# A change to a kernel

A Trainium2 kernel in raw Bass. Each change is traced through the code before it is run; then its result is given, and at the end why.

## The inputs

From the reference program:

~~~python
kernel_name = 'mk_lm_tower_d1_tok_ids1024_r4_69df43'
~~~

The reference program's inputs, by name, type and shape:

~~~text
x: int32 [32, 512]
L0_tok_W: float32 [256, 50257]
L0_attn_Win_f: float32 [1024, 256]
L0_attn_convw_f: float32 [512, 4]
L0_attn_convb_f: float32 [512]
L0_attn_Wx_f: float32 [80, 512]
L0_attn_Wdt_f: float32 [512, 16]
L0_attn_bdt_f: float32 [512]
L0_attn_Alog_f: float32 [512, 32]
L0_attn_Dp_f: float32 [512]
L0_attn_Wout_f: float32 [256, 512]
L0_attn_ln_g_f: float32 [256]
L0_attn_ln_b_f: float32 [256]
L0_attn_Win_b: float32 [1024, 256]
L0_attn_convw_b: float32 [512, 4]
L0_attn_convb_b: float32 [512]
L0_attn_Wx_b: float32 [80, 512]
L0_attn_Wdt_b: float32 [512, 16]
L0_attn_bdt_b: float32 [512]
L0_attn_Alog_b: float32 [512, 32]
L0_attn_Dp_b: float32 [512]
L0_attn_Wout_b: float32 [256, 512]
L0_attn_ln_g_b: float32 [256]
L0_attn_ln_b_b: float32 [256]
L0_attn_Wfuse: float32 [256, 512]
L0_attn_bfuse: float32 [256]
L0_ffn_ln1_weight: float32 [256]
L0_ffn_ln1_bias: float32 [256]
L0_ffn_ln2_weight: float32 [256]
L0_ffn_ln2_bias: float32 [256]
L0_ffn_qkv_weight: float32 [384, 256]
L0_ffn_proj_weight: float32 [256, 256]
L0_ffn_router_weight: float32 [256, 8]
L0_ffn_moe_w1: float32 [8, 256, 512]
L0_ffn_moe_w2: float32 [8, 512, 256]
~~~

## The kernel

This version passes the check below. Parts that the changes do not touch are left out, as marked.

~~~python
import numpy as np
from contextlib import ExitStack
import concourse.bass as bass
from concourse import mybir
F32 = mybir.dt.float32
F32R = mybir.dt.float32r
BF16 = mybir.dt.bfloat16
I32 = mybir.dt.int32
U32 = mybir.dt.uint32
ALU = mybir.AluOpType
ACT = mybir.ActivationFunctionType
AX_X = mybir.AxisListType.X
P = 128
# ... lines 14 to 22 left out
SEQ = 512
# ... lines 24 to 32 left out
def mamba_stage(nc, tok_ids, table, w, h1_dram):
    ctx = ExitStack()
    with ctx:
        def sb(name, shape, dt=F32):
            return ctx.enter_context(nc.sbuf_tensor(name, shape, dt))
        def sem(name):
            return ctx.enter_context(nc.semaphore(name))
# ... lines 40 to 101 left out
        names = """c_tab cv xl_ok ld_w ld_ids prep_a prep_w prep_v idc_ok gath st_ok lnv_ok lnr_ok xn_ok xt_ps xt_ok h0_ok
          u_ps a_ok z_ps z_ok uc_ok xd_ps xd_ok bc_ok bcast xd_st dt_ps v_ok vc_ok y_ok l_ok w_ok g_ok
          d0_ok dt_ok dtu_ok tp_ok da_ok h_ok hc_ok q_ok q2_ok yv_ok yz_ok xm_ok qd_ps gt_ok ct_ok cnt_ps
          fl_ok s_ps o_ps fo_ok sq_ok ss_ps rv_ok rr_ok f_ps fin_ok h1_st gt2 e_bc e_da e_tp e_h e_hc e_y""".split()
        S = {n: sem("m_" + n) for n in names}
# ... lines 107 to 251 left out
        def _(act):
# ... lines 253 to 259 left out
            for d in range(DIRS):
                act.activation(amat[d][:], amat[d][:], ACT.Copy, scale=-1.0).then_inc(S["prep_a"], 1)
            act.wait_ge(S["prep_a"], 3 * DIRS)
            def row_var(t):
# ... lines 264 to 266 left out
                act.activation(r2[:], pss[:, 0:TT], ACT.Identity, bias=eps[:], scale=1.0 / DM).then_inc(S["rv_ok"], 1)
            def xt_copy(s):
                for k in range(KD):
                    act.wait_ge(S["xt_ps"], KD * s + k + 1)
                    act.activation(xt[0][:, k, :], pj[k][:], ACT.Copy).then_inc(S["xt_ok"], 1)
            def last_tap_and_bias(t, d):
                tap = TAPS - 1
                for m in range(MD):
# ... lines 275 to 278 left out
                    act.activation(uc[d][:, m, :], pj[m][:], ACT.Identity, bias=convb[d][:, m:m + 1],
                                   scale=convw[d][:, m, tap:tap + 1]).then_inc(S["a_ok"], 1)
# ... lines 281 to 290 left out
            def xd_copy(t, d):
# ... lines 292 to 294 left out
                act.activation(xd[d][0:NX, :], px[0:NX, :], ACT.Copy).then_inc(S["xd_ok"], 1)
# ... lines 296 to 308 left out
            def softplus_exp(t):
                for m in range(MD):
# ... lines 311 to 313 left out
                    act.activation(y[:, m, :], lg[:, m, :], ACT.Exp, scale=-1.0).then_inc(S["y_ok"], 1)
# ... lines 315 to 318 left out
            def decays(t, d):
                for m in range(MD):
                    act.wait_ge(S["dt_ok"], NP * t + m // 2 + 1)
                    act.activation(y[:, m, :], v[:, m, :], ACT.Exp, scale=amat[d][:, m, 0:1]).then_inc(S["da_ok"], 1)
            def project_copies(t):
                for k in range(KD):
# ... lines 325 to 328 left out
                    act.activation(fo[:, k, :], po[k][:], ACT.Copy).then_inc(S["fo_ok"], 1)
            def more_states(t, d):
                wait_apart(act, S["fl_ok"], 3 * t + 3)
                go = act.value_load(live[0:1, d:d + 1], min_val=0, max_val=1)
                with act.If(go > 0):
                    with act.Fori(1, NS) as n:
                        c = act.snap(act_count)
                        for m in range(MD):
                            act.wait_ge(S["e_h"], c * MD + m + 1)
                            act.wait_ge(S["h_ok"], MD * t + m + 1)
                            act.activation(y[:, m, :], v[:, m, :], ACT.Exp, scale=amat[d][:, m, bass.ds(n, 1)]
# ... lines 340 to 386 left out
        def _(pe):
            mm = nc.tensor.matmul
# ... lines 389 to 391 left out
            for d in range(DIRS):
                for k in range(KD):
                    mm(po[0][:, 0:DM], fo[:, 0, (d * KD + k) * P:(d * KD + k + 1) * P], wfus[d][:, k, :],
                       start=(d == 0 and k == 0), stop=False)
            mm(po[0][:, 0:DM], ones[0:1, :], bfus[:], start=False, stop=True).then_inc(S["ct_ok"], 1)
# ... lines 397 to 405 left out
            def in_proj(t, d, half, tiles):
                ps = ("u_ps", "z_ps")[half]
                for m in tiles:
# ... lines 409 to 414 left out
                    for k in range(KD):
                        for n, (wp, xp) in enumerate(PARTS):
                            i = mm(pj[m][:], win[d][wp][:, k, c:c + P], xt[xp][:, k, :],
                                   start=(k == 0 and n == 0), stop=(k == KD - 1 and n == 2))
                    i.then_inc(S[ps], 1)
            def x_dbl(t, d):
                if not (isinstance(t, int) and t == 0):
                    pe.wait_ge(S["fl_ok"], 3 * t)
                for m in range(MD):
                    pe.wait_ge(S["uc_ok"], MD * t + m + 1)
                    i = mm(px[0:NX, :], wx[d][:, m, :], uc[d][:, m, :], start=(m == 0), stop=(m == MD - 1))
                i.then_inc(S["xd_ps"], 1)
            def dt_proj(t, d):
                pe.wait_ge(S["xd_ok"], t + 1)
                for m in range(MD):
                    pe.wait_ge(S["z_ok"], MD * t + m + 1)
                    mm(pj[m][:], wdt[d][2 * NS:NX, m * P:(m + 1) * P], xd_rows(d), start=True, stop=True
                       ).then_inc(S["dt_ps"], 1)
            def dead_sums(t, d):
                pe.wait_ge(S["xm_ok"], t + 1)
                for m in range(MD):
                    i = mm(px[:, m:m + 1], wdta[d][2 * NS:NX, m * P:(m + 1) * P], xmax[2 * NS:NX, :],
                           start=True, stop=True)
                i.then_inc(S["qd_ps"], 1)
            def dead_count(t):
                pe.wait_ge(S["gt_ok"], 2 * t + 2)
                mm(px[:, 8:8 + MD], ones[:], dgt[:], start=True, stop=True).then_inc(S["cnt_ps"], 1)
            def state_sum(t):
# ... lines 443 to 447 left out
                mm(pss[:], smask0[:], bcp[:], start=True, stop=True).then_inc(S["s_ps"], 1)
            def out_proj(t, d):
                for k in range(KD):
                    if k == 0 and not (isinstance(t, int) and t == 0):
                        pe.wait_ge(S["fin_ok"], TT * t)
                    for m in range(MD):
                        pe.wait_ge(S["yz_ok"], NP * t + m // 2 + 1)
                        i = mm(po[k][:], wout[d][:, m, k * P:(k + 1) * P], yz[:, m, :],
                               start=(m == 0), stop=(m == MD - 1))
                    i.then_inc(S["o_ps"], 1)
            def row_squares(t, last=False):
# ... lines 459 to 461 left out
                for j in range(TT):
                    for k in range(KD):
                        i = mm(pss[:, j:j + 1], sq[:, k, j * P:(j + 1) * P], ones[:, 0:1],
                               start=(k == 0), stop=(k == KD - 1))
                i.then_inc(S["ss_ps"], 1)
            def fusion(t, d):
                pe.wait_ge(S["fo_ok"], KD * (t + 1))
                for h in range(2):
                    for jj in range(2):
                        j = 2 * h + jj
                        for k in range(KD):
                            i = mm(po[h][:, jj * DM:(jj + 1) * DM], fo[:, k, j * P:(j + 1) * P], wfus[d][:, k, :],
# ... lines 474 to 508 left out
        def _(dve):
# ... lines 510 to 562 left out
            def conv(t, d):
                for pair, n in ((0, 0), (0, 1), (0, 2), (1, 0), (1, 1), (1, 2)):
                    tap = TAPS - 2 - n
                    late, early = slice(n + 1, SEQ), slice(0, SEQ - n - 1)
                    to, of = (late, early) if d == 0 else (early, late)
                    for m in (2 * pair, 2 * pair + 1):
                        if n == 0:
                            dve.wait_ge(S["a_ok"], MD * t + m + 1)
                        else:
                            dve.wait_ge(S["cv"], PAD * MD * t + 6 * pair + 2 * (n - 1) + m % 2 + 1)
                        stt(uc[d][:, m, to], pj[m][:, of], convw[d][:, m, tap:tap + 1], uc[d][:, m, to],
                            ALU.mult, ALU.add).then_inc(S["cv"], 1)
            def bc_product(t, d):
                dve.wait_ge(S["xd_ok"], t + 1)
                if not (isinstance(t, int) and t == 0):
                    dve.wait_ge(S["s_ps"], t)
# ... lines 579 to 595 left out
            def pairs():
                return [(h, slice(2 * h, 2 * h + 2)) for h in range(NP)]
            def over_pair(row):
                return row.unsqueeze(1).to_broadcast([P, 2, SEQ])
            def softplus(t):
                for h, mm in pairs():
                    dve.wait_ge(S["y_ok"], MD * t + 2 * h + 2)
                    ts(wk[:, mm, :], y[:, mm, :], 1.0, None, ALU.add).then_inc(S["w_ok"], 1)
                for h, mm in pairs():
                    dve.wait_ge(S["w_ok"], NP * t + h + 1)
                    dve.wait_ge(S["l_ok"], MD * t + 2 * h + 2)
                    stt(wk[:, mm, :], wk[:, mm, :], 1.0, lg[:, mm, :], ALU.subtract, ALU.subtract
                        ).then_inc(S["g_ok"], 1)
                for h, mm in pairs():
                    dve.wait_ge(S["g_ok"], NP * t + h + 1)
                    tt(wk[:, mm, :], y[:, mm, :], wk[:, mm, :], ALU.subtract).then_inc(S["d0_ok"], 1)
                for h, mm in pairs():
                    dve.wait_ge(S["d0_ok"], NP * t + h + 1)
                    stt(v[:, mm, :], v[:, mm, :], 0.0, wk[:, mm, :], ALU.max, ALU.add).then_inc(S["dt_ok"], 1)
            def scan(t, d):
                step = slice(None) if d == 0 else slice(None, None, -1)
# ... lines 617 to 621 left out
            def dead_part(t, d):
                dve.wait_ge(S["s_ps"], t + 1)
                dve.wait_ge(S["fl_ok"], 3 * t + 2)
                for h, mm in pairs():
                    stt(qq[:, mm, :], over_pair(pss[:]), dall[:], v[:, mm, :], ALU.mult, ALU.mult
# ... lines 627 to 631 left out
            def outputs(t, d):
                for h, mm in pairs():
                    dve.wait_ge(S["h_ok"], MD * t + 2 * h + 2)
                    tt(tp[:, mm, :], tp[:, mm, :], over_pair(bb[d][:, 1, :]), ALU.mult).then_inc(S["hc_ok"], 1)
            def more_states(t, d):
                wait_apart(dve, S["fl_ok"], 3 * t + 3)
                go = dve.value_load(live[0:1, d:d + 1], min_val=0, max_val=1)
                step = slice(None) if d == 0 else slice(None, None, -1)
                with dve.If(go > 0):
                    with dve.Fori(1, NS) as n:
# ... lines 642 to 645 left out
                        for m in range(MD):
                            at = MD * c + m + 1
                            dve.wait_ge(S["e_y"], at)
                            tt(eh, wk[:, m, :], bb[1 - d][:, 0, :], ALU.mult).then_inc(S["e_tp"], 1)
                            dve.wait_ge(S["e_tp"], at)
                            dve.wait_ge(S["e_da"], at)
                            nc.vector.tensor_tensor_scan(sq[:, 0, step], y[:, m, step], sq[:, 0, step], 0.0, ALU.mult, ALU.add
                                                         ).then_inc(S["e_h"], 1)
                            dve.wait_ge(S["e_h"], at + 1)
                            tt(eh, eh, bb[1 - d][:, 1, :], ALU.mult).then_inc(S["e_hc"], 1)
                            dve.wait_ge(S["e_hc"], at)
                            dve.wait_ge(S["q2_ok"], MD * (t + 1))
                            tt(qq[:, m, :], qq[:, m, :], eh, ALU.add).then_inc(S["e_y"], 1)
                        dve.reg_add(dve_count, dve_count, 1)
                    wait_apart(dve, S["e_y"], dve.snap(dve_count) * MD + 1)
                with dve.Else():
                    dve.nop()
            def sums(t):
                for h, mm in pairs():
                    dve.wait_ge(S["hc_ok"], NP * t + h + 1)
                    dve.wait_ge(S["q2_ok"], MD * t + 2 * h + 2)
                    tt(tp[:, mm, :], tp[:, mm, :], qq[:, mm, :], ALU.add).then_inc(S["yv_ok"], 1)
            def gate(t, d):
                if not (isinstance(t, int) and t == 0):
                    dve.wait_ge(S["o_ps"], KD * t)
                dve.wait_ge(S["z_ok"], MD * (t + 1))
                for h, mm in pairs():
                    dve.wait_ge(S["yv_ok"], NP * t + h + 1)
                    tt(yz[:, mm, :], tp[:, mm, :], zs[d][:, mm, :], ALU.mult).then_inc(S["yz_ok"], 1)
            def finish(t, d, s_of):
                dve.wait_ge(S["rr_ok"], t + 1)
                if d == 0:
                    dve.wait_ge(S["h0_ok"], s_of + 1)
                elif not (isinstance(s_of, int) and s_of == 0):
                    dve.wait_ge(S["h1_st"], 16 * s_of)
                if d == 1:
                    dve.wait_ge(S["fin_ok"], TT * t)
                for j in range(TT):
                    dve.wait_ge(S["f_ps"], 2 * t + j // 2 + 1)
                    src = h0c[:, bass.ds(s_of % 2, 1), j, :].squeeze(1)
                    dst = src if d == 0 else h1o[:, j, :]
                    stt(dst, po[j // 2][:, (j % 2) * DM:(j % 2 + 1) * DM], r3[:, j:j + 1], src,
                        ALU.mult, ALU.add).then_inc(S["fin_ok"], 1)
            dve_count = dve.alloc_register("dve_states")
            dve.reg_mov(dve_count, 0)
            dve.nop().then_inc(S["e_h"], 1)
            dve.nop().then_inc(S["e_y"], 1)
            ln_stats(0)
            ln_apply(0)
            xt_low(0)
            conv(0, 0)
            bc_product(0, 0)
            dead_test(0, 0)
            dead_mask(0, 0)
            softplus(0)
            def slots(s, first):
                for d in range(DIRS):
                    t = 2 * s + d
                    conv(t + 1, 1 - d)
                    if d == 0:
                        ln_stats(s + 1)
                    dead_part(t, d)
                    if d == 0:
                        ln_apply(s + 1)
                    scan(t, d)
                    bc_product(t + 1, 1 - d)
                    more_states(t, d)
                    outputs(t, d)
                    if d == 0:
                        xt_low(s + 1)
                    sums(t)
                    gate(t, d)
                    dead_test(t + 1, 1 - d)
                    if not (first and d == 0):
                        finish(t - 1, 1 - d, s - 1 if d == 0 else s)
                    dead_mask(t + 1, 1 - d)
                    softplus(t + 1)
            slots(0, True)
            with dve.Fori(1, NSEQ) as s:
                slots(s, False)
            finish(2 * NSEQ - 1, 1, NSEQ - 1)
NCH = 32
BB = 16
NG = 4
NQ = 4
# ... lines 731 to 740 stand in the diff
PAIR = 512
X_ROWS = NSEQ * SEQ + PAIR
XW = DM + 4
TOKEN, FIRST, AHEAD, SECOND = DM, DM + 1, DM + 2, DM + 3
PICKS = 14
ROUTES = 27
TABLES = 8 + 2 * NQ + 2 + 2 * NE + NQ
NT = NSEQ * SEQ // P
MASKED = -3.0e38
def attention_stage(nc, w, h1_dram, out, xd_dram, both_all):
    ctx = ExitStack()
    with ctx:
        def sb(name, shape, dt=F32):
            return ctx.enter_context(nc.sbuf_tensor(name, shape, dt))
        wq = sb("a_wq", [P, KD, QT, P])
        wp = sb("a_wp", [P, 2, DM])
        wr = sb("a_wr", [P, KD, NE])
        lnw = sb("a_lnw", [P, 2, KD])
        lnb = sb("a_lnb", [P, 2, KD])
        ident = sb("a_ident", [P, P])
        cmask = sb("a_cmask", [P, S_A])
        vmask = sb("a_vmask", [P, NG * HD])
        gmask = sb("a_gmask", [GD, NG])
        nh = sb("a_nh", [P, TT])
        h1 = sb("a_h1", [P, TT, DM])
        stats = sb("a_stats", [P, TT, 6])
        mv = sb("a_mv", [P, TT, 2])
        ve = sb("a_ve", [P, 2, TT])
        rs1 = sb("a_rs1", [P, 2, TT])
        mean = sb("a_mean", [P, (NCH + 2) * TT])
# ... lines 771 to 778 stand in the diff
        mx = sb("a_mx", [P, BB, NG])
        sm = sb("a_sm", [P, BB, NG])
        rs = sb("a_rs", [P, BB, NG])
        pt = sb("a_pt", [P, BB, P])
        ao = sb("a_ao", [P, 2, SEQ])
        hb = sb("a_hb", [P, TT, DM])
        fi = sb("a_fi", [P, TT, DM])
        hh = sb("a_hh", [P, TT, DM])
        bs = sb("a_bs", [P, TT, DM])
        st2 = sb("a_st2", [P, TT, 6])
        mv2 = sb("a_mv2", [P, TT, 2])
        ve2 = sb("a_ve2", [P, TT])
        rr2 = sb("a_rr2", [P, TT])
        x2 = sb("a_x2", [P, TT, DM])
        x2t = sb("a_x2t", [P, KD, SEQ])
        lgc = sb("a_lgc", [P, TT, NE])
        expert = sb("a_expert", [P, NE])
        seen = sb("a_seen", [P, NE])
        ones = sb("a_ones", [P, P], BF16)
        before = sb("a_before", [P, P], BF16)
        top = sb("a_top", [P, TOP, TT])
        pick = [sb(f"a_pick{k}", [P, TT]) for k in range(TOP)]
        gap = sb("a_gap", [P, TT])
        odds = sb("a_odds", [P, TT])
        whole = sb("a_whole", [P, TT])
        first = sb("a_first", [P, TT])
        token = sb("a_token", [P, TT])
        flag = sb("a_flag", [P, TT, NE])
        rest = sb("a_rest", [P, TT, NE])
        hot = [sb(f"a_hot{k}", [P, TT, NE]) for k in range(TOP)]
        both = sb("a_both", [P, TT, NE], BF16)
        row = sb("a_row", [P, TT, NE])
        hrow = [sb(f"a_hrow{k}", [P, TT, NE]) for k in range(TOP)]
        dest = sb("a_dest", [P, TOP, TT])
        idx = sb("a_idx", [P, TOP, TT], I32)
        xs = sb("a_xs", [P, TT, XW])
        A = [ctx.enter_context(nc.psum_tensor(f"a_pa{i}", [P, SEQ], F32)) for i in range(4)]
        B = [ctx.enter_context(nc.psum_tensor(f"a_pb{i}", [P, SEQ], F32)) for i in range(4)]
        names = """c0 ld_w ld_h ld_hb st1 rq1 core_ok t1_ps lt_ok qk_ps qk_ok v_ps v_ok s_ps s_ok mx_ok
          sub_ok ex_ok su_ok rc_ok p_ok pt_ps pt_ok av_ps ao_ok pr_ps fi_ok hh_ok bs_ok st2 ve2 rr2 x2_ok t2_ps x2t_ok
          lg_ps lg_ok st_b rt rk_ps xs_ok od_ok scat""".split()
        S = {n: ctx.enter_context(nc.semaphore("a_" + n)) for n in names}
        block = ctx.enter_context(nc.Block())
        def wait_apart(eng, *waits):
            waits = [(s, v if isinstance(v, int) else eng.to_reg(v)) for s, v in waits]
            eng.wait_ge(S["c0"], 1)
            for semaphore, value in waits:
                if not (isinstance(value, int) and value <= 0):
                    eng.wait_ge(semaphore, value)
        def after(eng, name, value):
            if not (isinstance(value, int) and value <= 0):
                eng.wait_ge(S[name], value)
        h1_v = h1_dram.rearrange("(s b) c -> b s c", s=NSEQ)
        out_v = out[0:NSEQ * SEQ, :].rearrange("(s b) c -> b s c", s=NSEQ)
        @block.sync
        def _(sp):
            for dst, name in ((wq, "wq"), (wr, "wr")):
                src = w[name].rearrange("(k p) j e -> p k j e", p=P) if name == "wq" else \
                    w[name].rearrange("(k p) e -> p k e", p=P)
                sp.dma_start(dst[:], src).then_inc(S["ld_w"], 16)
            sp.dma_start(wp[:], w["wp"]).then_inc(S["ld_w"], 16)
            sp.dma_start(lnw[:], w["lnw"]).then_inc(S["ld_w"], 16)
            sp.dma_start(lnb[:], w["lnb"]).then_inc(S["ld_w"], 16)
            def load(dst, c, name):
                b0 = c * BB if isinstance(c, int) else (c * BB) % SEQ
                for j in range(TT):
                    sp.dma_start(dst[:, j, :], h1_v[bass.ds(b0 + 4 * j, 4), :, :]).then_inc(S[name], 16)
            load(h1, 0, "ld_h")
            sp.wait_ge(S["core_ok"], TT)
            load(h1, 1, "ld_h")
            def results(c):
                sp.wait_ge(S["bs_ok"], c + 1)
                b0 = c * BB
                for j in range(TT):
                    sp.dma_start(out_v[bass.ds(b0 + 4 * j, 4), :, :], bs[:, j, :]).then_inc(S["st_b"], 16)
            def slot(c):
                sp.wait_ge(S["core_ok"], TT * (c + 2))
                load(h1, c + 2, "ld_h")
                after(sp, "bs_ok", c)
                load(hb, c, "ld_hb")
# ... lines 859 to 868 left out
        def _(pool):
# ... lines 870 to 872 left out
            for tile, value in ((ident, 0.0), (cmask, 0.0), (vmask, 0.0), (gmask, 1.0)):
# ... lines 874 to 876 left out
            pool.affine_select(out=gmask[:], in_=gmask[:], compare_op=ALU.is_ge, fill=0.0, base=0,
                               pattern=[[-HD, NG]], channel_multiplier=1).then_inc(S["c0"], 1)
            pool.wait_ge(S["c0"], done + 1)
            pool.affine_select(out=gmask[:], in_=gmask[:], compare_op=ALU.is_ge, fill=0.0, base=HD - 1,
                               pattern=[[HD, NG]], channel_multiplier=-1).then_inc(S["c0"], 1)
# ... lines 882 to 887 left out
            for q in range(NQ):
                rows = slice(S_A * q, S_A * (q + 1))
                pool.affine_select(out=cmask[rows, :], in_=cmask[rows, :], compare_op=ALU.is_ge, fill=MASKED, base=0,
                                   pattern=[[-1, S_A]], channel_multiplier=1).then_inc(S["c0"], 1)
                pool.wait_ge(S["c0"], done + 1)
                pool.memset(vmask[rows, HD * q:HD * (q + 1)], 1.0).then_inc(S["c0"], 1)
                pool.wait_ge(S["c0"], done + 2)
                done += 2
            pool.memset(ones[:], 1.0).then_inc(S["c0"], 1)
            pool.wait_ge(S["c0"], done + 1)
            pool.affine_select(out=before[:], in_=ones[:], compare_op=ALU.is_gt, fill=0.0, base=0,
                               pattern=[[1, P]], channel_multiplier=-1).then_inc(S["c0"], 1)
            pool.wait_ge(S["c0"], done + 2)
            done += 2
            for e in range(NE):
                pool.memset(expert[:, e:e + 1], float(e)).then_inc(S["c0"], 1)
                pool.wait_ge(S["c0"], done + 1)
                pool.memset(seen[:, e:e + 1], float(e * X_ROWS)).then_inc(S["c0"], 1)
                pool.wait_ge(S["c0"], done + 2)
                done += 2
            for q in range(NQ):
                pool.iota(token[S_A * q:S_A * (q + 1), :], [[4, TT]], base=q - BB, channel_multiplier=SEQ,
                          allow_small_or_imprecise_dtypes=True).then_inc(S["c0"], 1)
                pool.wait_ge(S["c0"], done + 1)
                done += 1
            assert done == TABLES
            def scales1(c):
                wait_apart(pool, (S["st1"], 2 * c + 2), (S["core_ok"], TT * c))
                pool.tensor_scalar(ve[:, 0, :], mv[:, :, 1], 1.0, EPS, ALU.mult, ALU.add).then_inc(S["rq1"], 1)
                pool.tensor_scalar(ve[:, 1, :], mv[:, :, 1], 1.0 + EPS, EPS * EPS, ALU.mult, ALU.add
                                   ).then_inc(S["rq1"], 1)
                pool.wait_ge(S["rq1"], 3 * c + 2)
                pool.tensor_tensor(rs1[:], ve[:], nh[:].unsqueeze(1).to_broadcast([P, 2, TT]), ALU.pow
                                   ).then_inc(S["rq1"], 1)
            def scales2(c):
                wait_apart(pool, (S["st2"], 2 * c + 2), (S["x2_ok"], TT * c))
                pool.tensor_scalar(ve2[:], mv2[:, :, 1], 1.0, EPS, ALU.mult, ALU.add).then_inc(S["ve2"], 1)
                pool.wait_ge(S["ve2"], c + 1)
                pool.tensor_tensor(rr2[:], ve2[:], nh[:], ALU.pow).then_inc(S["rr2"], 1)
            def per_row(tile, i):
                return tile[:, 4 * i:4 * i + 4, :].unsqueeze(3).to_broadcast([P, 4, NG, S_A])
            def subtract_max(c):
                for n, i in enumerate(BANKS):
                    pool.wait_ge(S["mx_ok"], 4 * c + n + 1)
                    pool.tensor_tensor(ss[:, 4 * i:4 * i + 4], ss[:, 4 * i:4 * i + 4], per_row(mx, i),
                                       ALU.subtract).then_inc(S["sub_ok"], 1)
            def normalise(c):
                for n, i in enumerate(BANKS):
                    pool.wait_ge(S["rc_ok"], 4 * c + n + 1)
                    pool.tensor_tensor(ss[:, 4 * i:4 * i + 4], ss[:, 4 * i:4 * i + 4], per_row(rs, i),
                                       ALU.mult).then_inc(S["p_ok"], 1)
            def base(c):
                pool.wait_ge(S["hh_ok"], 2 * (c + 1))
                after(pool, "st_b", 16 * TT * c)
                pool.tensor_tensor(bs[:], hh[:], hb[:], ALU.add).then_inc(S["bs_ok"], 1)
            def send(c):
                wait_apart(pool, (S["rt"], ROUTES * (c + 1)), (S["xs_ok"], c + 1))
                for j in range(TT):
                    for k in range(TOP):
                        pool.indirect_dma_start(out=xd_dram, out_offset=bass.IndirectOffsetOnAxis(
                            ap=idx[:, k, j:j + 1].bitcast(U32), axis=0), in_=xs[:, j, :], in_offset=None
                            ).then_inc(S["scat"], 16)
            scales1(0)
            scales1(1)
            def slot(c):
                subtract_max(c)
                if not (isinstance(c, int) and c == 0):
                    scales2(c - 1)
                normalise(c)
                scales1(c + 2)
                if not (isinstance(c, int) and c == 0):
                    base(c - 1)
                if not (isinstance(c, int) and c < 2):
                    send(c - 2)
            slot(0)
            slot(1)
            with pool.Fori(2, NCH) as c:
                slot(c)
            base(NCH - 1)
            scales2(NCH - 1)
            send(NCH - 2)
            send(NCH - 1)
            pool.wait_ge(S["scat"], 16 * TT * TOP * NCH)
        @block.scalar
        def _(act):
            act.wait_ge(S["ld_w"], 16 * 5)
            def lt_copy(c):
                for k in range(KD):
# ... lines 976 to 993 stand in the diff
                each = B[0][GD:P, :].rearrange("p (b s) -> p b s", b=BB).unsqueeze(2)
                act.activation(vs[GD:P], each.to_broadcast([GD, BB, NG, S_A]), ACT.Copy).then_inc(S["qk_ok"], 1)
            def exp(c, n):
                i = BANKS[n]
                act.wait_ge(S["sub_ok"], 4 * c + n + 1)
                act.activation(ss[:, 4 * i:4 * i + 4], ss[:, 4 * i:4 * i + 4], ACT.Exp, scale=HD ** -0.5
                               ).then_inc(S["ex_ok"], 1)
            def pt_copy(c):
                for n, i in enumerate(BANKS):
                    act.wait_ge(S["pt_ps"], 4 * c + n + 1)
                    after(act, "av_ps", 4 * c)
                    act.activation(pt[:, 4 * i:4 * i + 4, :], A[i][:].rearrange("p (b n) -> p b n", b=4), ACT.Copy
                                   ).then_inc(S["pt_ok"], 1)
            def ao_copy(c):
                for n, i in enumerate(BANKS):
                    act.wait_ge(S["av_ps"], 4 * c + n + 1)
                    after(act, "pr_ps", 2 * c)
                    src = B[AV_BANK[n]][0:GD, :].rearrange("p (b q s) -> p q b s", b=4, q=NQ)
                    for h in range(2):
                        dst = ao[GD * h:GD * (h + 1), :, i * P:(i + 1) * P].rearrange("p q (b s) -> p q b s", b=4)
                        act.activation(dst, src[:, 2 * h:2 * h + 2], ACT.Copy).then_inc(S["ao_ok"], 1)
            def x2t_copy(c):
                for k in range(KD):
                    act.wait_ge(S["t2_ps"], KD * c + k + 1)
                    after(act, "lg_ps", c)
                    act.activation(x2t[:, k, :], A[k][:], ACT.Identity, bias=lnb[:, 1, k:k + 1],
                                   scale=lnw[:, 1, k:k + 1]).then_inc(S["x2t_ok"], 1)
            def rows_copy(c):
                act.wait_ge(S["x2_ok"], TT * (c + 1))
                after(act, "scat", 16 * TT * TOP * c)
                act.activation(xs[:, :, 0:DM], x2[:], ACT.Copy).then_inc(S["xs_ok"], 1)
            def second_odds(c):
                act.wait_ge(S["rt"], ROUTES * c + PICKS)
                act.activation(odds[:], gap[:], ACT.Exp).then_inc(S["od_ok"], 1)
            act.wait_ge(S["c0"], TABLES)
            lt_copy(0)
            for q in range(NQ):
                q_copy(0, q)
            k_copy(0)
            vs_copy(0)
            lt_copy(1)
            def slot(c):
                for n in range(4):
                    exp(c, n)
                if not (isinstance(c, int) and c < 2):
                    second_odds(c - 2)
                for q in range(NQ):
                    q_copy(c + 1, q)
                k_copy(c + 1)
                vs_copy(c + 1)
                if not (isinstance(c, int) and c == 0):
                    x2t_copy(c - 1)
                pt_copy(c)
                ao_copy(c)
                act.wait_ge(S["qk_ps"], QT * (c + 2))
                lt_copy(c + 2)
                if not (isinstance(c, int) and c == 0):
                    rows_copy(c - 1)
            slot(0)
            slot(1)
            with act.Fori(2, NCH) as c:
                slot(c)
            x2t_copy(NCH - 1)
            second_odds(NCH - 2)
            rows_copy(NCH - 1)
            second_odds(NCH - 1)
        @block.tensor
        def _(pe):
            mm = nc.tensor.matmul
            pe.wait_ge(S["ld_w"], 16 * 5)
            pe.wait_ge(S["c0"], TABLES)
            def values_before(c, ahead):
                return min(c + ahead + 1, NCH) if isinstance(c, int) else c + ahead + 1
            def turn1(c):
                pe.wait_ge(S["core_ok"], TT * (c + 1))
                for k in range(KD):
                    if k == 0:
                        after(pe, "ao_ok", 8 * (c - 1))
                        after(pe, "qk_ok", QK * c)
                    for j in range(TT):
                        i = nc.tensor.transpose(B[k][:, j * P:(j + 1) * P], core[:, j, k * P:(k + 1) * P], ident[:])
                    i.then_inc(S["t1_ps"], 1)
            def qk(c):
# ... lines 1077 to 1083 stand in the diff
            def turn_v(c):
                for i in range(2):
                    for bb_ in range(8):
                        b = 8 * i + bb_
                        rows = vs[GD:P, b].rearrange("p g s -> p (g s)")
                        n = nc.tensor.transpose(B[V_BANK[i]][:, bb_ * GD:(bb_ + 1) * GD], rows, ident[GD:P, GD:P])
                    n.then_inc(S["v_ps"], 1)
# ... lines 1091 to 1103 stand in the diff
                    if n == 2:
                        after(pe, "x2t_ok", KD * c)
                    for b in range(4):
                        o = nc.tensor.transpose(A[i][:, b * P:(b + 1) * P],
                                                ss[:, 4 * i + b, :, :].rearrange("p g t -> p (g t)"), ident[:])
                    o.then_inc(S["pt_ps"], 1)
            def products(c):
                for n, i in enumerate(BANKS):
                    if n == 0:
                        pe.wait_ge(S["v_ok"], 2 * (c + 1))
                    elif n == 1:
                        pe.wait_ge(S["qk_ok"], QK * (c + 2))
                    elif n == 3:
                        after(pe, "lg_ok", c)
                        if not (isinstance(c, int) and c < 2):
                            pe.wait_ge(S["rt"], ROUTES * (c - 2) + PICKS + 2)
                    pe.wait_ge(S["pt_ok"], 4 * c + n + 1)
                    for b in range(4):
                        o = mm(B[AV_BANK[n]][0:GD, b * P:(b + 1) * P], vb[:, 4 * i + b, :], pt[:, 4 * i + b, :],
                               start=True, stop=True)
                    o.then_inc(S["av_ps"], 1)
            def project(c):
                for n, j in enumerate(BANKS):
                    pe.wait_ge(S["ao_ok"], 8 * c + 2 * n + 2)
                    for q in range(2):
                        o = mm(A[j // 2][:, (j % 2) * DM:(j % 2 + 1) * DM], ao[:, q, j * P:(j + 1) * P], wp[:, q, :],
                               start=(q == 0), stop=(q == 1))
                    if n % 2:
                        o.then_inc(S["pr_ps"], 1)
            def turn2(c, last=False):
                pe.wait_ge(S["x2_ok"], TT * (c + 1))
                if last:
                    pe.wait_ge(S["hh_ok"], 2 * (c + 1))
                else:
                    pe.wait_ge(S["s_ok"], 4 * (c + 2))
                for k in range(KD):
                    for j in range(TT):
                        i = nc.tensor.transpose(A[k][:, j * P:(j + 1) * P], x2[:, j, k * P:(k + 1) * P], ident[:])
                    i.then_inc(S["t2_ps"], 1)
            def router(c):
                pe.wait_ge(S["x2t_ok"], KD * (c + 1))
                pe.wait_ge(S["v_ok"], 2 * values_before(c, 1))
                for j in range(TT):
                    for k in range(KD):
                        i = mm(B[2][:, j * NE:(j + 1) * NE], x2t[:, k, j * P:(j + 1) * P], wr[:, k, :],
                               start=(k == 0), stop=(k == KD - 1))
                i.then_inc(S["lg_ps"], 1)
            def ranks(c):
                pe.wait_ge(S["rt"], ROUTES * c + PICKS)
                pe.wait_ge(S["v_ok"], 2 * values_before(c, 2))
                for j in range(TT + 1):
                    out = B[2][:, (TT + j) * NE:(TT + j + 1) * NE]
                    for i in range(j):
                        n = mm(out, ones[:], both[:, i, :], start=(i == 0), stop=(j == TT and i == TT - 1))
                    if j < TT:
                        n = mm(out, before[:], both[:, j, :], start=(j == 0), stop=True)
                n.then_inc(S["rk_ps"], 1)
            turn1(0)
            qk(0)
            turn1(1)
            def slot(c):
                scores(c)
                turn_v(c)
                qk(c + 1)
                if not (isinstance(c, int) and c == 0):
                    turn2(c - 1)
                    if not (isinstance(c, int) and c < 2):
                        ranks(c - 2)
                turn_p(c)
                if not (isinstance(c, int) and c == 0):
                    router(c - 1)
                products(c)
                project(c)
                turn1(c + 2)
            slot(0)
            slot(1)
            with pe.Fori(2, NCH) as c:
                slot(c)
            turn2(NCH - 1, True)
            ranks(NCH - 2)
# ... lines 1184 to 1188 left out
        def _(dve):
# ... lines 1190 to 1209 left out
            def v_copy(c):
                for i in range(2):
                    dve.wait_ge(S["v_ps"], 2 * c + i + 1)
                    after(dve, "av_ps", 4 * c)
                    tt(vb[:, 8 * i:8 * i + 8, :], B[V_BANK[i]][:].rearrange("p (b n) -> p b n", b=8),
                       vmask[:].unsqueeze(1).to_broadcast([P, 8, NG * HD]), ALU.mult).then_inc(S["v_ok"], 1)
            def maxima(c):
                for n, i in enumerate(BANKS):
                    part = ss[:, 4 * i:4 * i + 4]
                    dve.wait_ge(S["s_ps"], 4 * c + n + 1)
                    after(dve, "pt_ps", 4 * c)
                    tt(part, A[i][:].rearrange("p (b g t) -> p b g t", b=4, g=NG),
                       cmask[:].unsqueeze(1).unsqueeze(1).to_broadcast([P, 4, NG, S_A]), ALU.add
# ... lines 1223 to 1225 left out
            def sums(c):
                for n, i in enumerate(BANKS):
# ... lines 1228 to 1238 left out
            def add_projection(c):
                for n, i in enumerate((1, 0)):
# ... lines 1241 to 1243 left out
                    tt(hh[:, 2 * i:2 * i + 2, :], A[i][:].rearrange("p (j e) -> p j e", j=2),
                       fi[:, 2 * i:2 * i + 2, :], ALU.add).then_inc(S["hh_ok"], 1)
            def stats2(c):
                for n, j in enumerate(BANKS):
# ... lines 1248 to 1261 left out
            def keep_logits(c):
# ... lines 1263 to 1265 left out
                nc.vector.tensor_copy(lgc[:], B[2][:, 0:TT * NE].rearrange("p (j e) -> p j e", j=TT)
# ... lines 1267 to 1271 left out
            def pick_experts(c):
# ... lines 1273 to 1275 left out
                for k in range(TOP):
                    src = (lgc, rest)[k]
                    nc.vector.tensor_reduce(top[:, k, :], src[:], AX_X, ALU.max).then_inc(S["rt"], 1)
                    dve.wait_ge(S["rt"], ROUTES * c + n + 1)
                    tt(flag[:], src[:], per_token(top[:, k, :]), ALU.is_lt).then_inc(S["rt"], 1)
# ... lines 1281 to 1294 left out
            def next_rows(c):
                dve.wait_ge(S["rk_ps"], c + 1)
                tt(row[:], B[2][:, TT * NE:2 * TT * NE].rearrange("p (j e) -> p j e", j=TT), per_expert(seen), ALU.add
                   ).then_inc(S["rt"], 1)
                dve.wait_ge(S["rt"], ROUTES * c + PICKS + 1)
                tt(seen[:], seen[:], B[2][:, 2 * TT * NE:(2 * TT + 1) * NE], ALU.add).then_inc(S["rt"], 1)
            def place(c):
                at = ROUTES * c + PICKS
# ... lines 1303 to 1306 left out
                for k in range(TOP):
                    dve.wait_ge(S["rt"], at + 3 + k)
                    nc.vector.tensor_reduce(dest[:, k, :], hrow[k][:], AX_X, ALU.add).then_inc(S["rt"], 1)
                dve.wait_ge(S["rt"], at + 5)
                nc.vector.reciprocal(first[:], whole[:]).then_inc(S["rt"], 1)
                ts(token[:], token[:], float(BB), None, ALU.add).then_inc(S["rt"], 1)
                dve.wait_ge(S["rt"], at + 7)
                after(dve, "scat", 16 * TT * TOP * c)
                nc.vector.tensor_copy(idx[:], dest[:]).then_inc(S["rt"], 1)
                dve.wait_ge(S["rt"], at + 8)
                tt(xs[:, :, SECOND], odds[:], first[:], ALU.mult).then_inc(S["rt"], 1)
                nc.vector.tensor_copy(xs[:, :, FIRST], pick[0][:]).then_inc(S["rt"], 1)
                dve.wait_ge(S["rt"], at + 9)
                nc.vector.tensor_copy(xs[:, :, TOKEN], token[:])
                dve.wait_ge(S["rt"], at + 11)
                tt(xs[:, :, AHEAD], first[:], xs[:, :, SECOND], ALU.subtract).then_inc(S["rt"], 1)
                dve.wait_ge(S["rt"], at + 13)
# ... lines 1324 to 1365 left out
HALF = 256
HT = HALF // P
MAX_PAIRS = NSEQ * SEQ // PAIR
def routing_stage(nc, both_all, expert, kept, plan):
    ctx = ExitStack()
    with ctx:
        def sb(name, shape, dt=F32):
            return ctx.enter_context(nc.sbuf_tensor(name, shape, dt))
        block_shape = [P, NTILE, NE]
        ident = sb("r_ident", [P, P])
        same = sb("r_same", [P, P])
# ... lines 1377 to 1392 left out
        S = {n: ctx.enter_context(nc.semaphore("r_" + n)) for n in "tab rows seq tot_ok counted few_ok kept_ps".split()}
        block = ctx.enter_context(nc.Block())
        @block.gpsimd
        def _(pool):
# ... lines 1397 to 1405 left out
            for q in range(4):
                rows = slice(S_A * q, S_A * (q + 1))
                for g in range(4):
                    cols = slice(S_A * g, S_A * (g + 1))
                    pool.tensor_copy(same[rows, cols], ident[rows, rows]).then_inc(S["tab"], 1)
                    n += 1
                    pool.wait_ge(S["tab"], n)
                    if q >= g:
                        pool.tensor_scalar(later[rows, cols], ident[rows, rows], -1.0, None, ALU.mult
# ... lines 1415 to 1417 left out
                    pool.affine_select(out=below[rows, cols], in_=ones[rows, cols], compare_op=ALU.is_gt, fill=0.0,
                                       base=0, pattern=[[1, S_A]], channel_multiplier=-1).then_inc(S["tab"], 1)
# ... lines 1420 to 1423 left out
        def _(pe):
            pe.wait_ge(S["tab"], TABLES_R)
            flat = both_all[:].rearrange("p t e -> p (t e)")
            for i in range(2):
                cols = slice(SEQ * i, SEQ * (i + 1))
# ... lines 1429 to 1436 left out
        def _(dve):
# ... lines 1438 to 1440 left out
            for e in range(NE):
                nc.vector.memset(expert[:, e:e + 1], float(e)).then_inc(S["rows"], 1)
                nc.vector.memset(row0[:, e:e + 1], float(e * X_ROWS)).then_inc(S["rows"], 1)
            for i in range(MAX_PAIRS - 1):
                nc.vector.memset(steps[:, i:i + 1], float(PAIR * (i + 1))).then_inc(S["rows"], 1)
            dve.wait_ge(S["rows"], 2 * NE + MAX_PAIRS - 1)
# ... lines 1447 to 1458 left out
            for i in range(2):
                part = ps_part[i][:].rearrange("p (t e) -> p t e", e=NE)
                rows = rank[:, half * i:half * (i + 1), :]
                tt(rows, rows, part, ALU.add).then_inc(S["seq"], 1)
# ... lines 1463 to 1491 left out
def expert_stage(nc, w1_dram, w2_dram, lnw_dram, xd_dram, out, plan, expert, kept):
    ctx = ExitStack()
    with ctx:
        def sb(name, shape, dt=F32):
            return ctx.enter_context(nc.sbuf_tensor(name, shape, dt))
# ... lines 1497 to 1514 left out
        p1 = [ctx.enter_context(nc.psum_tensor(f"e_p1{i}", [P, 2, HALF], F32)) for i in range(4)]
# ... lines 1516 to 1518 left out
        S = {n: ctx.enter_context(nc.semaphore("e_" + n)) for n in names}
# ... lines 1520 to 1525 left out
        def experts(eng, name, turn, weights=None):
            done = eng.alloc_register(name)
            eng.reg_mov(done, 0)
            with eng.Fori(0, NE // 2) as pair:
                for i in range(2):
                    e = 2 * pair + i
                    turns = eng.value_load(plan[0:1, 0, bass.ds(e, 1)], min_val=1, max_val=MAX_PAIRS)
                    if weights:
                        weights(pair, i, eng.snap(done))
                    with eng.Fori(0, turns) as c:
                        turn(pair, i, c, eng.snap(done))
# ... lines 1537 to 1539 left out
        def _(sp):
# ... lines 1541 to 1548 left out
            def turn(pair, i, c, q):
                for n in range(2):
                    sp.wait_ge(S["t_ps"], 2 * q + n + 1)
                    sp.wait_ge(S["slot_ok"], 2 * q + n + 1)
                    rows = xd_dram[bass.ds((2 * pair + i) * X_ROWS + c * PAIR + n * HALF, HALF), :]
                    sp.dma_start(x[n][:], rows.rearrange("(p j) c -> p j c", p=P)).then_inc(S[f"ld_x{n}"], 16)
# ... lines 1555 to 1560 left out
        def _(pool):
# ... lines 1562 to 1571 left out
            def split_weights(e, i):
# ... lines 1573 to 1575 left out
                for n, (raw, parts) in enumerate(((w1s, w1[i]), (w2s, w2[i]))):
# ... lines 1577 to 1588 left out
            def weights(pair, i, q):
                e = 2 * pair + i + 1
# ... lines 1591 to 1596 left out
            def turn(pair, i, c, q):
# ... lines 1598 to 1608 left out
        def _(pe):
            mm = nc.tensor.matmul
# ... lines 1611 to 1626 left out
            def first_product(q, n, i):
                pe.wait_ge(S["xt_ok"], 2 * q + n + 3)
                pe.wait_ge(S["af_ok"], 4 * q + 2 * n + 1)
                for m in range(MF):
                    bank = p1[2 * n + m // 2]
                    for k in range(KD):
                        for s, (wp, xp) in enumerate(PARTS):
                            o = mm(bank[:, m % 2, :], w1[i][wp][:, k, m * P:(m + 1) * P], xt[n][xp][:, k, :],
# ... lines 1635 to 1637 left out
            def second_product(q, n, i):
                pe.wait_ge(S["y_ok"], HT * (2 * q + n + 1))
                for j in range(HT):
                    for m in range(MF):
                        if j == 0 and m % 2 == 0:
                            pe.wait_ge(S["a_ok"], 4 * q + 2 * n + m // 2 + 3)
                        for s, (wp, ap) in enumerate(PARTS):
                            o = mm(p2[n][:, j, :], a[n][ap][:, m, j * P:(j + 1) * P], w2[i][wp][:, m, :],
                                   start=(m == 0 and s == 0), stop=(m == MF - 1 and s == 2))
                o.then_inc(S["f2_ps"], 1)
            def turn(pair, i, c, q):
                turn_rows(q, 1)
                pe.wait_ge(S["w_ok"], 8 * pair + 4 * i + 4)
# ... lines 1651 to 1657 left out
        def _(act):
# ... lines 1659 to 1662 left out
            def move(q, n):
                act.wait_ge(S["t_ps"], 2 * q + n + 3)
                act.wait_ge(S["xt_ok"], 2 * q + n + 2)
                for k in range(KD):
                    o = act.activation(xf[:, k, :], pt[n][:, k, :], ACT.Identity, bias=ln[:, 1, k:k + 1],
                                       scale=ln[:, 0, k:k + 1])
                o.then_inc(S["xf_ok"], 1)
            move(0, 0)
            def turn(pair, i, c, q):
# ... lines 1672 to 1681 left out
        def _(dve):
# ... lines 1683 to 1710 left out
            def split_a(q, n):
                dve.wait_ge(S["f2_ps"], 2 * q + n + 1)
                for b in range(2):
                    part = slice(2 * b, 2 * b + 2)
# ... lines 1715 to 1724 left out
            def turn(pair, i, c, q):
# ... lines 1726 to 1728 left out
                shares(q, 0, 2 * pair + i)
                split_a(q, 1)
                shares(q, 1, 2 * pair + i)
# ... lines 1732 to 1736 left out
def build(nc, h, out):
    h1_dram = nc.dram_tensor("h1_rows", [NSEQ * SEQ, DM], F32).ap()
    xd_dram = nc.dram_tensor("expert_in", [NE * X_ROWS, XW], F32).ap()
# ... lines 1740 to 1751 left out
def mamba_layout(i):
    out = {}
    for d, suffix in enumerate("fb"):
# ... lines 1755 to 1768 left out
def attention_layout(i):
    f = "L0_ffn_"
    w = i[f + "qkv_weight"].reshape(NG, NQ + 2, HD, DM)
    ln = {n: np.stack([per_chunk(i[f + "ln1_" + n]), per_chunk(i[f + "ln2_" + n])], 1) for n in ("weight", "bias")}
    return dict(
        wq=w.transpose(3, 1, 0, 2).reshape(DM, QT, P),
        wp=i[f + "proj_weight"].reshape(DM, NG, 2, 2, HD).transpose(2, 1, 4, 3, 0).reshape(P, 2, DM),
# ... lines 1776 to 1798 left out
~~~

## The check

Each version is built for the chip and then run in the instruction-level simulator with its race detector on. The run must end, and the outputs must be finite and agree with the reference within bounds. A version can fail by a data race, a semaphore race, a deadlock, NaN or inf, wrong values, a read of memory that it has not written, or a refusal by the build. The simulator fills memory that was never written with NaN and refuses most reads of bytes that still belong to an earlier tile. The race detector takes semaphore waits and drains, with what follows from them, as order. Queue order serves between TensorE's matmuls and transposes, except in the row-tile case below; on another engine it does not order a compute instruction's write after an earlier compute instruction's read, whatever the distance. It also counts as data races, when nothing orders them, two engines on one PSUM bank and 32-partition quadrant, reads included; two matmuls from different row tiles of one tiling mode into one bank and quadrant; and two Pool instructions in which different Q7 cores both read or both write the same 16 partitions, the cores being counted from each operand's start partition. A wait on an engine's compute instruction covers its earlier compute instructions. Most reads of SBUF or PSUM bytes last written under another tensor's name are refused, padding included.

## Change 1, to the kernel above

~~~diff
--- before.py
+++ after.py
@@ -731,10 +731,11 @@
 HD = 16
 S_A = 32
 NE = 8
-QK = NQ + NG + 1
+QK = 2 * (NQ + NG) + 1
 QT = 3
 BANKS = (2, 3, 0, 1)
 AV_BANK = (3, 0, 1, 2)
+TWO_ROWS = (4, 1, 6, 3, 0, 5, 2, 7)
 V_BANK = (3, 2)
 GD = NG * HD
 TOP = 2
@@ -771,8 +772,8 @@
         r1 = sb("a_r1", [P, (NCH + 2) * TT])
         core = sb("a_core", [P, TT, DM])
         lt = sb("a_lt", [P, KD, SEQ])
-        qt = sb("a_qt", [GD, BB, NQ, S_A])
-        kb = sb("a_kb", [GD, BB, NG, S_A])
+        qt = sb("a_qt", [P, BB // 2, NQ, S_A])
+        kb = sb("a_kb", [P, BB // 2, NG, S_A])
         vs = sb("a_vs", [P, BB, NG, S_A])
         vb = sb("a_vb", [P, BB, NG * HD])
         ss = sb("a_ss", [P, BB, NG, S_A])
@@ -976,18 +977,22 @@
                     act.wait_ge(S["t1_ps"], KD * c + k + 1)
                     act.activation(lt[:, k, :], B[k][:], ACT.Identity, bias=lnb[:, 0, k:k + 1],
                                    scale=lnw[:, 0, k:k + 1]).then_inc(S["lt_ok"], 1)
+            def by_parity(bank, rows):
+                return bank[rows, :].rearrange("p (b o s) -> p o b s", b=BB // 2, o=2)
             def q_copy(c, q):
                 act.wait_ge(S["qk_ps"], QT * c + q // 2 + 1)
                 after(act, "s_ps", 4 * c)
-                rows = slice(GD * (q % 2), GD * (q % 2 + 1))
-                act.activation(qt[:, :, q, :], B[q // 2][rows, :].rearrange("p (b s) -> p b s", b=BB), ACT.Copy
-                               ).then_inc(S["qk_ok"], 1)
+                src = by_parity(B[q // 2], slice(GD * (q % 2), GD * (q % 2 + 1)))
+                for o in range(2):
+                    act.activation(qt[GD * o:GD * (o + 1), :, q, :], src[:, o], ACT.Copy).then_inc(S["qk_ok"], 1)
             def k_copy(c):
                 act.wait_ge(S["qk_ps"], QT * (c + 1))
                 after(act, "s_ps", 4 * c)
+                src = by_parity(B[0], slice(0, GD))
                 for g in range(NG):
-                    act.activation(kb[:, :, g, :], B[0][0:GD, :].rearrange("p (b s) -> p b s", b=BB), ACT.Copy,
-                                   scale=gmask[:, g:g + 1]).then_inc(S["qk_ok"], 1)
+                    for o in range(2):
+                        act.activation(kb[GD * o:GD * (o + 1), :, g, :], src[:, o], ACT.Copy, scale=gmask[:, g:g + 1]
+                                       ).then_inc(S["qk_ok"], 1)
             def vs_copy(c):
                 act.wait_ge(S["qk_ps"], QT * (c + 1))
                 after(act, "v_ps", 2 * c)
@@ -1077,7 +1082,7 @@
                 pe.wait_ge(S["lt_ok"], KD * (c + 1))
                 for t in range(QT):
                     if t == 2:
-                        pe.wait_ge(S["qk_ok"], QK * c + 2)
+                        pe.wait_ge(S["qk_ok"], QK * c + 4)
                     for k in range(KD):
                         i = mm(B[t % 2][:], wq[:, k, t, :], lt[:, k, :], start=(k == 0), stop=(k == KD - 1))
                     i.then_inc(S["qk_ps"], 1)
@@ -1091,13 +1096,16 @@
             def scores(c):
                 pe.wait_ge(S["qk_ok"], QK * (c + 1))
                 after(pe, "pt_ok", 4 * c)
-                for n, i in enumerate(BANKS):
-                    if n == 2:
+                for n, pair in enumerate((1, 0)):
+                    if n == 1:
                         after(pe, "hh_ok", 2 * c)
-                    for b in range(4):
-                        o = mm(A[i][:, b * P:(b + 1) * P], qt[:, 4 * i + b].rearrange("p q s -> p (q s)"),
-                               kb[:, 4 * i + b].rearrange("p g t -> p (g t)"), start=True, stop=True)
-                    o.then_inc(S["s_ps"], 1)
+                    for at, bb_ in enumerate(TWO_ROWS):
+                        b = 8 * pair + bb_
+                        rows = slice(GD * (b % 2), GD * (b % 2 + 1))
+                        o = mm(A[b // 4][:, (b % 4) * P:(b % 4 + 1) * P], qt[rows, b // 2].rearrange("p q s -> p (q s)"),
+                               kb[rows, b // 2].rearrange("p g t -> p (g t)"), start=True, stop=True)
+                        if at >= 6:
+                            o.then_inc(S["s_ps"], 1)
             def turn_p(c):
                 for n, i in enumerate(BANKS):
                     pe.wait_ge(S["p_ok"], 4 * c + n + 1)
~~~

### Trace

1. The diff, hunk by hunk.
 - Constants: `QK` goes from 9 to `2 * (NQ + NG) + 1` = 17; `TWO_ROWS = (4, 1, 6, 3, 0, 5, 2, 7)` is new.
 - Buffers: `qt` and `kb` go from `[GD, BB, 4, S_A]` to `[P, BB // 2, 4, S_A]`, that is from 64 partitions × 16 batches to 128 partitions × 8 batches.
 - ScalarE: `by_parity` is new. `q_copy` and `k_copy` issue one activation per parity `o`, into partitions 0-63 or 64-127, each incrementing `qk_ok`.
 - TensorE `qk`: the wait before `t == 2` becomes `QK * c + 4`.
 - TensorE `scores`: loops over pairs (1, 0) and then `TWO_ROWS`, with operands on partitions 0-63 or 64-127. It writes banks `A[b // 4]`, and `s_ps` rises at `at` 6 and 7.

2. Count of `qk_ok`. For one c, four `q_copy` calls give 8, `k_copy` gives 4 × 2 = 8, and `vs_copy` gives 1, in all 17 = `QK`. `qk(c)` computes t = 0 into `B[0]`, t = 1 into `B[1]` and t = 2 into `B[0]` again. Before t = 2, `B[0]` must have been read by `q_copy(c, 0)` and `q_copy(c, 1)`, which now give 4 increments. For c = 0 the wait is 4; for c = 1 it is 21; for c = 5 it is 89. The other printed uses, `QK * c`, `QK * (c + 1)` and `QK * (c + 2)`, follow the constant. No wait falls inside a call's two increments. The count closes.

3. Is the regrouping of batches right? `"p (b o s) -> p o b s"` with b = 8, o = 2, s = 32 covers 512 columns, so batch 2b + o sits at columns (2b + o) · 32. `src[:, o]` is [64, 8, 32] and its destination `qt[GD * o:GD * (o + 1), :, q, :]` is [64, 8, 32]. `scores` reads `qt[rows, b // 2]` with `rows` chosen by `b % 2`. Batch 9 therefore reads partitions 64-127 at index 4, which `o = 1, b = 4` wrote. Both parities and all q or g are written, so the whole of `qt` and `kb` is written before `scores(c)` passes `QK * (c + 1)`. No unwritten byte is read.

4. Are the copies legal? They read PSUM from start partition 0 or 64 and write SBUF at start partition 0 or 64, always 64 partitions. The scale `gmask[:, g:g + 1]` has 64 rows, matching the source `B[0][0:GD]` and the channel count. For o = 1 the input and scale start at partition 0 and the output at 64. The existing `q_copy` already moved source partitions 64-127 to destination 0-63, though that form carried no pointer scale; the Trainium skill states no partition-equality rule for ScalarE's scale. The source and scale start together here, so per-channel values are the ones intended. All dtypes are F32, and `qt` and `kb` each fall from 8192 to 4096 bytes per partition, so space is no issue.

5. Can a copy overwrite `qt` still being read? `q_copy(c)` and `k_copy(c)` wait for `s_ps >= 4 * c`. In each call of `scores`, `at >= 6` holds twice per pair, so 4 increments per c as before. The final increment is on the last matmul (pair 0, `bb_ = 7`), and matmuls complete in program order by the Trainium skill's TensorE page. The reuse closes.

6. Does VectorE's `maxima` read a finished bank? It waits for `4 * c + n + 1` over banks 2, 3, 0, 1. For pair 1, `A[2]` takes `bb_` 1, 3, 0, 2, its last at position 6; `A[3]` takes 4, 6, 5, 7, its last at position 7. So value `4c + 1` marks `A[2]` whole and `4c + 2` marks `A[3]` whole. Pair 0 gives `A[0]` and `A[1]` the same way. The PE then writes only the other bank while VectorE reads one. This closes too.

7. Is each bank free before it is rewritten? `after(pe, "pt_ok", 4 * c)` covers the transposes of the earlier c in all `A` banks. `hh_ok` at `n == 1` guards `A[0]` and `A[1]`, which pair 0 writes, as `n == 2` did for banks 0 and 1. That is unchanged in effect.

8. Now the row tiles. The contraction is 64 rows, so even b uses the row tile at 0 and odd b the one at 64; the output covers all 128 partitions, four quadrants. In which order do they meet the banks? For pair 1:
 - at 0: b = 12, `A[3]`, row 0
 - at 1: b = 9, `A[2]`, row 64
 - at 2: b = 14, `A[3]`, row 0
 - at 3: b = 11, `A[2]`, row 64
 - at 4: b = 8, `A[2]`, row 0
 - at 5: b = 13, `A[3]`, row 64
 - at 6: b = 10, `A[2]`, row 0
 - at 7: b = 15, `A[3]`, row 64
 
 Neighbours 0/1, 2/3, 4/5 and 6/7 go to different banks. Neighbours 3 and 4 do not: both write `A[2]`, columns 384-511 and then 0-127, from row tiles 64 and 0. Neighbours 2 and 5 likewise share `A[3]` across row tiles.

9. Does anything order 3 before 4? The inner loop holds only `mm` and the two late `then_inc` calls; it has no `wait_ge`. The waits `qk_ok` and `pt_ok` stand before the pair loop, and `hh_ok` stands at `n == 1`, after pair 1. The first `s_ps` increment comes at position 6. Queue order is the only relation, and the check excepts it across row tiles.

10. Could disjoint columns save the pair? The PSUM page of the Trainium skill says that different row tiles cannot access one bank at the same time and that software must synchronise them; two TensorE writes from different row tiles of one tiling mode into one bank × quadrant raise a collision, measured at 4 or more columns. These have 128 columns. The clash goes by bank and quadrant, so separate columns do not help. In-order start and completion of matmuls does not close it either, since different row tiles run concurrently with starts about 4 ns apart.

11. When is it met? `scores(0)` runs in `slot(0)` with every wait satisfiable: `turn1(0)`, `qk(0)` and the ScalarE copies precede it. The pair at positions 3 and 4 is therefore issued in the first slot, and pair 0 repeats it in `A[0]` (b = 3, then b = 0). Middle and last trips repeat it.

12. Remaining places. `turn_v` uses row tile 64 into `B[3]` and `B[2]`, while `scores` writes only `A`, so no shared bank arises there. `qk(c + 1)` contracts over 128 rows into `B`, and `turn_p` is a full 128-row transpose into `A` behind `p_ok`. The regrouped arithmetic equals the former product per batch, and each matmul has `start=True, stop=True`, so no accumulation is lost.

13. Weighing. Counts, buffers, shapes and reads all close. `TWO_ROWS` keeps the concurrent neighbours apart within each half, but its middle step, `bb_` 3 to 0, changes row tile within `A[2]` with no wait. That is present on every schedule from the first slot. The forecast is a data race, a PSUM bank conflict between two matmuls.

Verdict before the run: it fails with a data race (chance of passing: 10 in 100).

### Result

The version failed with a data race.

~~~text
PsumBankConflict: PSUM bank conflict (core 0): PE WRITE(a_pa2) and the earlier PE WRITE(a_pa2) both use PSUM bank 2, partitions 0-31, and nothing orders them: the earlier instruction is PE instruction #5885 and engine PE is only synchronized with PE instructions through #5873. PSUM collision: two Tensor Engine matmuls from different row tiles (stationary operands at SBUF partitions 64 and 0, tiling mode 64x128) write the same PSUM bank quadrant (partitions 0-127 and 0-127) without ordering. The PE array runs different row tiles of one tiling mode concurrently; on trn2 this is NRT error 1004 (PSUM_COLLISION) at 4 or more fp32 columns per matmul and silently wrong sums at 1-2 columns.
Prior Instruction I-4409 :  PE Matmult out=[dt.float32@a_pa2_set+384:[[512, 128], [1, 128]]] in=[dt.float32@a_kb_set+66176:[[1024, 64], [1, 128]], dt.float32@a_qt_set+66176:[[1024, 64], [1, 128]]] start_tensor_calc=True stop_tensor_calc=True tile_size=(64, 128) tile_position=(64, 0) 
Current Instruction I-4410 :  PE Matmult out=[dt.float32@a_pa2_set:[[512, 128], [1, 128]]] in=[dt.float32@a_kb_set+512:[[1024, 64], [1, 128]], dt.float32@a_qt_set+512:[[1024, 64], [1, 128]]] start_tensor_calc=True stop_tensor_calc=True tile_size=(64, 128) tile_position=(0, 0) 
~~~

## Trying a fix

Steps 8 to 10 found this: I-4409 (row tile 64, `a_pa2` column 384, `bb_` 3) and I-4410 (row tile 0, column 0, `bb_` 0) lack order. A repair needs one row tile per bank; splitting batches by `(b // 4) % 2` gives that without waits.

~~~diff
--- before.py
+++ after.py
@@ -736,5 +736,5 @@
 BANKS = (2, 3, 0, 1)
 AV_BANK = (3, 0, 1, 2)
-TWO_ROWS = (4, 1, 6, 3, 0, 5, 2, 7)
+TWO_ROWS = (0, 4, 1, 5, 2, 6, 3, 7)
 V_BANK = (3, 2)
 GD = NG * HD
@@ -978,19 +978,23 @@
                     act.activation(lt[:, k, :], B[k][:], ACT.Identity, bias=lnb[:, 0, k:k + 1],
                                    scale=lnw[:, 0, k:k + 1]).then_inc(S["lt_ok"], 1)
-            def by_parity(bank, rows):
-                return bank[rows, :].rearrange("p (b o s) -> p o b s", b=BB // 2, o=2)
+            def by_bank(bank, rows):
+                return bank[rows, :].rearrange("p (h o n) -> p o h n", h=2, o=2)
+            def copy_from(src, o):
+                return src[:, o].rearrange("p h (r s) -> p h r s", r=4)
+            def copy_to(tile, o, j):
+                return tile[GD * o:GD * (o + 1), :, j, :].rearrange("p (h r) s -> p h r s", h=2)
             def q_copy(c, q):
                 act.wait_ge(S["qk_ps"], QT * c + q // 2 + 1)
                 after(act, "s_ps", 4 * c)
-                src = by_parity(B[q // 2], slice(GD * (q % 2), GD * (q % 2 + 1)))
+                src = by_bank(B[q // 2], slice(GD * (q % 2), GD * (q % 2 + 1)))
                 for o in range(2):
-                    act.activation(qt[GD * o:GD * (o + 1), :, q, :], src[:, o], ACT.Copy).then_inc(S["qk_ok"], 1)
+                    act.activation(copy_to(qt, o, q), copy_from(src, o), ACT.Copy).then_inc(S["qk_ok"], 1)
             def k_copy(c):
                 act.wait_ge(S["qk_ps"], QT * (c + 1))
                 after(act, "s_ps", 4 * c)
-                src = by_parity(B[0], slice(0, GD))
+                src = by_bank(B[0], slice(0, GD))
                 for g in range(NG):
                     for o in range(2):
-                        act.activation(kb[GD * o:GD * (o + 1), :, g, :], src[:, o], ACT.Copy, scale=gmask[:, g:g + 1]
+                        act.activation(copy_to(kb, o, g), copy_from(src, o), ACT.Copy, scale=gmask[:, g:g + 1]
                                        ).then_inc(S["qk_ok"], 1)
             def vs_copy(c):
@@ -1102,7 +1106,8 @@
                     for at, bb_ in enumerate(TWO_ROWS):
                         b = 8 * pair + bb_
-                        rows = slice(GD * (b % 2), GD * (b % 2 + 1))
-                        o = mm(A[b // 4][:, (b % 4) * P:(b % 4 + 1) * P], qt[rows, b // 2].rearrange("p q s -> p (q s)"),
-                               kb[rows, b // 2].rearrange("p g t -> p (g t)"), start=True, stop=True)
+                        half, at_b = (b // 4) % 2, 4 * pair + b % 4
+                        rows = slice(GD * half, GD * (half + 1))
+                        o = mm(A[b // 4][:, (b % 4) * P:(b % 4 + 1) * P], qt[rows, at_b].rearrange("p q s -> p (q s)"),
+                               kb[rows, at_b].rearrange("p g t -> p (g t)"), start=True, stop=True)
                         if at >= 6:
                             o.then_inc(S["s_ps"], 1)
~~~

`A[0]` and `A[2]` now take only row tile 0, `A[1]` and `A[3]` only row tile 64, on every trip. Positions 6 and 7 still finish `A[2]` then `A[3]`, or `A[0]` then `A[1]`, so `s_ps` keeps its meaning, and `qk_ok` stays at 17. The copies store batch 8h + 4o + r at index 4h + r, which `scores` reads. The new risk is the four-dimensional copy views, or a fault the conflict hid; both look small. Chance of passing: 87 in 100.

The patched version passed the check.

Within `scores` each `A` bank now takes one row tile, and the check found no conflict there; the new order and the copy views were not run apart, nor was this version on a chip. The try says that a repair "needs one row tile per bank". That is too strict: a wait on the matmul of one tile before the next tile writes the same bank would also order them. The patch cures the fault in both pairs, keeps the alternation of row tiles and adds no wait. "`A[1]` and `A[3]` only row tile 64" holds within `scores` alone: `turn_p` writes all four banks with 128-row transposes, and `project` and `turn2` write `A[0]` and `A[1]`.

## Why change 1 failed

The rule comes from the Trainium skill's PSUM page: different row tiles of one tiling mode may not write one bank and quadrant unsynchronised, disjoint columns included. Before the change `qt` and `kb` had 64 partitions, so all score matmuls used one row tile and queue order sufficed. A chip would be harmed too: the page measured error 1004 at 4 or more columns, and these matmuls have 128.

The trace in hindsight. The forecast was right. Step 8 decided it, by tabulating row tile and bank for each position; steps 9 and 10 closed the ways out by queue order and disjoint columns.

Step 6 says "The PE then writes only the other bank while VectorE reads one". That is too narrow: within `scores`, after `A[2]` is released the PE writes `A[3]` and then, once past `hh_ok`, `A[1]` and `A[0]`. None of these is the bank released, so the conclusion holds. Step 8 calls positions 2 and 5 neighbours; they are three apart, though nothing orders them either.

The pass of the patched version settles step 4's doubt for the simulator: a scale at partition 0 with output at 64 is accepted there. The clash on `A[3]` (positions 2 and 5, step 8) was not reported, as the check stopped earlier; the patched version lacks it.

To carry over. When matmuls are split over row tiles of one tiling mode, as here at partitions 0 and 64, list row tile, PSUM bank and output quadrants for each in issue order, and check that no bank and quadrant receives two row tiles without a wait that covers the earlier matmul, or an explicit drain, between; separate columns do not help.
